# Building the destination one-hot matrix on the vector engine from a per-tile shifted iota, one two-input compare per half slot

A Trainium2 kernel in raw Bass, reviewed for correctness before it was run.

## The reference

~~~python
import numpy as np
import jax
import jax.numpy as jnp
def _softmax(x, axis=-1):
    return jax.nn.softmax(x, axis=axis)
def _gelu(x):
    return jax.nn.gelu(x, approximate=True)
def _silu(x):
    return jax.nn.silu(x)
def _sigmoid(x):
    return jax.nn.sigmoid(x)
def _layernorm(x, axis=-1, eps=1e-05):
    m = jnp.mean(x, axis=axis, keepdims=True)
    v = jnp.var(x, axis=axis, keepdims=True)
    return (x - m) / jnp.sqrt(v + eps)
def _scatter_add(tgt, idx, src, axis=0):
    return tgt.at[idx].add(src)
def _segment_sum(src, seg, n):
    return jax.ops.segment_sum(src, seg, n)
kernel_name = 'mk_gps_d1_gnn_r8_ee1035'
def setup_inputs(seed: int=0):
    np.random.seed(seed)
    _w = jnp.asarray
    def _rec_inputs():
        import jax
        import jax.numpy as jnp
        _gk = jax.random.key(seed)
        x = -0.0003713 + 1 * jax.random.normal(jax.random.fold_in(_gk, 1), (6250, 256), jnp.float32)
        src = jax.random.randint(jax.random.fold_in(_gk, 2), (200000,), 0, 6250, jnp.int32)
        dst = jnp.minimum((6250 * jax.random.uniform(jax.random.fold_in(_gk, 3), (200000,)) ** 2.0).astype(jnp.int32), 49999)
        _o = jnp.argsort(dst, stable=True)
        src = src[_o]
        dst = dst[_o]
        return (x, src, dst)
    x, src, dst = _rec_inputs()
    def _L0_gnn_setup():
        import jax, jax.numpy as jnp
        import numpy as np
        N_NODES = 6250
        N_EDGES = 100000
        FEATURES = 256
        HEADS = 8
        HEAD_DIM = FEATURES // HEADS
        LAYERS = 3
        NEG_SLOPE_ATTN = 0.2
        NEG_SLOPE_ACT = 0.01
        def _gat_layer(x, W, al, ar, b, src, dst, apply_act):
            h = (x @ W).reshape(N_NODES, HEADS, HEAD_DIM)
            el = jnp.einsum('nhd,hd->nh', h, al)
            er = jnp.einsum('nhd,hd->nh', h, ar)
            e = jax.nn.leaky_relu(el[src] + er[dst], negative_slope=NEG_SLOPE_ATTN)
            m = jax.ops.segment_max(e, dst, num_segments=N_NODES)
            ex = jnp.exp(e - m[dst])
            s = jax.ops.segment_sum(ex, dst, num_segments=N_NODES)
            a = ex / s[dst]
            msg = h[src] * a[:, :, None]
            out = jax.ops.segment_sum(msg, dst, num_segments=N_NODES)
            out = out + b.reshape(1, HEADS, HEAD_DIM)
            out = out.reshape(N_NODES, FEATURES)
            if apply_act:
                out = jax.nn.leaky_relu(out, negative_slope=NEG_SLOPE_ACT)
            return out
        key = jax.random.key(seed)
        ks = jax.random.split(key, 7)
        x = jax.random.normal(ks[0], (N_NODES, FEATURES), dtype=jnp.float32)
        src = jax.random.randint(ks[1], (N_EDGES,), 0, N_NODES, dtype=jnp.int32)
        dst = jax.random.randint(ks[2], (N_EDGES,), 0, N_NODES, dtype=jnp.int32)
        W = jax.random.normal(ks[3], (LAYERS, FEATURES, FEATURES), dtype=jnp.float32) / np.sqrt(FEATURES)
        al = jax.random.normal(ks[4], (LAYERS, HEADS, HEAD_DIM), dtype=jnp.float32) * 0.1
        ar = jax.random.normal(ks[5], (LAYERS, HEADS, HEAD_DIM), dtype=jnp.float32) * 0.1
        b = jnp.zeros((LAYERS, FEATURES), dtype=jnp.float32)
        return {'x': x, 'src': src, 'dst': dst, 'W': W, 'al': al, 'ar': ar, 'b': b}
    _L0_gnn_all = _L0_gnn_setup()
    _L0_gnn_in = {k: v for k, v in _L0_gnn_all.items() if k in ('W', 'al', 'ar', 'b')}
    del _L0_gnn_all
    def _L0_mix_setup():
        import jax, jax.numpy as jnp
        import numpy as np
        NUM_HEADS = 8
        key = jax.random.key(seed)
        ks = jax.random.split(key, 5)
        B, N, C = (8, 2048, 256)
        x = jax.random.normal(ks[0], (B, N, C), dtype=jnp.float32)
        Wq = jax.random.normal(ks[1], (C, C), dtype=jnp.float32) * 0.02
        Wkv = jax.random.normal(ks[2], (2 * C, C), dtype=jnp.float32) * 0.02
        Wproj = jax.random.normal(ks[3], (C, C), dtype=jnp.float32) * 0.02
        bproj = jnp.zeros((C,), dtype=jnp.float32)
        return {'x': x, 'Wq': Wq, 'Wkv': Wkv, 'Wproj': Wproj, 'bproj': bproj}
    _L0_mix_all = _L0_mix_setup()
    _L0_mix_in = {k: v for k, v in _L0_mix_all.items() if k in ('Wq', 'Wkv', 'Wproj', 'bproj')}
    del _L0_mix_all
    def _L0_ffn_setup():
        import jax, jax.numpy as jnp
        import numpy as np
        E = 8
        K = 2
        D = 256
        H = 512
        DOUT = 256
        EPS = 1e-05
        key = jax.random.key(seed)
        ks = jax.random.split(key, 9)
        s = 0.02
        return {'x': jax.random.normal(ks[0], (4, 1024, D), jnp.float32), 'gamma': 1.0 + 0.05 * jax.random.normal(ks[1], (D,), jnp.float32), 'beta': 0.05 * jax.random.normal(ks[2], (D,), jnp.float32), 'Wr': 0.01 * jax.random.normal(ks[3], (D, E), jnp.float32), 'br': jnp.zeros((E,), jnp.float32), 'W1': s * jax.random.normal(ks[4], (E, D, H), jnp.float32), 'b1': s * jax.random.normal(ks[5], (E, H), jnp.float32), 'W2': s * jax.random.normal(ks[6], (E, H, DOUT), jnp.float32), 'b2': s * jax.random.normal(ks[7], (E, DOUT), jnp.float32)}
    _L0_ffn_all = _L0_ffn_setup()
    _L0_ffn_in = {k: v for k, v in _L0_ffn_all.items() if k in ('gamma', 'beta', 'Wr', 'br', 'W1', 'b1', 'W2', 'b2')}
    del _L0_ffn_all
    return {'x': x, 'src': src, 'dst': dst, 'L0_gnn_W': _L0_gnn_in['W'], 'L0_gnn_al': _L0_gnn_in['al'], 'L0_gnn_ar': _L0_gnn_in['ar'], 'L0_gnn_b': _L0_gnn_in['b'], 'L0_mix_Wq': _L0_mix_in['Wq'], 'L0_mix_Wkv': _L0_mix_in['Wkv'], 'L0_mix_Wproj': _L0_mix_in['Wproj'], 'L0_mix_bproj': _L0_mix_in['bproj'], 'L0_ffn_gamma': _L0_ffn_in['gamma'], 'L0_ffn_beta': _L0_ffn_in['beta'], 'L0_ffn_Wr': _L0_ffn_in['Wr'], 'L0_ffn_br': _L0_ffn_in['br'], 'L0_ffn_W1': _L0_ffn_in['W1'], 'L0_ffn_b1': _L0_ffn_in['b1'], 'L0_ffn_W2': _L0_ffn_in['W2'], 'L0_ffn_b2': _L0_ffn_in['b2']}
def reference(x, src, dst, L0_gnn_W, L0_gnn_al, L0_gnn_ar, L0_gnn_b, L0_mix_Wq, L0_mix_Wkv, L0_mix_Wproj, L0_mix_bproj, L0_ffn_gamma, L0_ffn_beta, L0_ffn_Wr, L0_ffn_br, L0_ffn_W1, L0_ffn_b1, L0_ffn_W2, L0_ffn_b2):
    import jax
    import jax.numpy as jnp
    def _L0_gnn_ref(x, src, dst, W, al, ar, b):
        import jax, jax.numpy as jnp
        import numpy as np
        N_NODES = 6250
        N_EDGES = 100000
        FEATURES = 256
        HEADS = 8
        HEAD_DIM = FEATURES // HEADS
        LAYERS = 3
        NEG_SLOPE_ATTN = 0.2
        NEG_SLOPE_ACT = 0.01
        def _gat_layer(x, W, al, ar, b, src, dst, apply_act):
            h = (x @ W).reshape(N_NODES, HEADS, HEAD_DIM)
            el = jnp.einsum('nhd,hd->nh', h, al)
            er = jnp.einsum('nhd,hd->nh', h, ar)
            e = jax.nn.leaky_relu(el[src] + er[dst], negative_slope=NEG_SLOPE_ATTN)
            m = jax.ops.segment_max(e, dst, num_segments=N_NODES)
            ex = jnp.exp(e - m[dst])
            s = jax.ops.segment_sum(ex, dst, num_segments=N_NODES)
            a = ex / s[dst]
            msg = h[src] * a[:, :, None]
            out = jax.ops.segment_sum(msg, dst, num_segments=N_NODES)
            out = out + b.reshape(1, HEADS, HEAD_DIM)
            out = out.reshape(N_NODES, FEATURES)
            if apply_act:
                out = jax.nn.leaky_relu(out, negative_slope=NEG_SLOPE_ACT)
            return out
        for i in range(LAYERS):
            x = _gat_layer(x, W[i], al[i], ar[i], b[i], src, dst, apply_act=i + 1 < LAYERS)
        return x
    def _L0_mix_ref(x, Wq, Wkv, Wproj, bproj):
        import jax, jax.numpy as jnp
        import numpy as np
        NUM_HEADS = 8
        B, N, C = x.shape
        h = NUM_HEADS
        d = C // h
        q = jnp.einsum('bnc,oc->bno', x, Wq).reshape(B, N, h, d).transpose(0, 2, 1, 3)
        kv = jnp.einsum('bnc,oc->bno', x, Wkv).reshape(B, N, 2, h, d)
        k = kv[:, :, 0].transpose(0, 2, 1, 3)
        v = kv[:, :, 1].transpose(0, 2, 1, 3)
        q = jax.nn.elu(q) + 1.0
        k = jax.nn.elu(k) + 1.0
        k_sum = k.sum(axis=2)
        D_inv = 1.0 / jnp.maximum(jnp.einsum('bhnd,bhd->bhn', q, k_sum), 1e-06)
        context = jnp.einsum('bhnd,bhne->bhde', k, v)
        attn = jnp.einsum('bhnd,bhde->bhne', q, context) * D_inv[..., None]
        out = attn.transpose(0, 2, 1, 3).reshape(B, N, C)
        out = jnp.einsum('bnc,oc->bno', out, Wproj) + bproj
        return out
    def _L0_ffn_ref(x, gamma, beta, Wr, br, W1, b1, W2, b2):
        import jax, jax.numpy as jnp
        import numpy as np
        E = 8
        K = 2
        D = 256
        H = 512
        DOUT = 256
        EPS = 1e-05
        mu = jnp.mean(x, axis=-1, keepdims=True)
        var = jnp.mean(jnp.square(x - mu), axis=-1, keepdims=True)
        xn = (x - mu) * jax.lax.rsqrt(var + EPS) * gamma + beta
        logits = jnp.einsum('bsd,de->bse', xn, Wr) + br
        top_vals, top_idx = jax.lax.top_k(logits, K)
        w = jax.nn.softmax(top_vals, axis=-1)
        w_full = jnp.einsum('bsk,bske->bse', w, jax.nn.one_hot(top_idx, E, dtype=w.dtype))
        y = jnp.zeros(x.shape[:-1] + (DOUT,), x.dtype)
        for e in range(E):
            h = jax.nn.gelu(jnp.einsum('bsd,dh->bsh', xn, W1[e]) + b1[e], approximate=False)
            y_e = jnp.einsum('bsh,hd->bsd', h, W2[e]) + b2[e]
            y = y + y_e * w_full[..., e, None]
        return y
    xn = _layernorm(x, axis=-1)
    x = x + _L0_gnn_ref(xn, src, dst, L0_gnn_W, L0_gnn_al, L0_gnn_ar, L0_gnn_b) + _L0_mix_ref(xn[None], L0_mix_Wq, L0_mix_Wkv, L0_mix_Wproj, L0_mix_bproj)[0]
    x = x + _L0_ffn_ref(_layernorm(x, axis=-1)[None], L0_ffn_gamma, L0_ffn_beta, L0_ffn_Wr, L0_ffn_br, L0_ffn_W1, L0_ffn_b1, L0_ffn_W2, L0_ffn_b2)[0]
    return x
_drawn_inputs = setup_inputs
def setup_inputs(seed=0):
    import zlib
    import numpy as np
    out = dict(_drawn_inputs(seed))
    spreads = {'L0_gnn_b': (0.0, 0.1), 'L0_mix_bproj': (0.0, 0.1), 'L0_ffn_br': (0.0, 0.1)}
    factors = {'L0_gnn_ar': 8.0,
     'L0_mix_Wq': 8.0,
     'L0_mix_Wkv': 8.0,
     'L0_mix_Wproj': 8.0,
     'L0_ffn_gamma': 6.063,
     'L0_ffn_beta': 4.857,
     'L0_ffn_b1': 8.0,
     'L0_ffn_b2': 4.323}
    for name, (base, spread) in spreads.items():
        noise = np.random.default_rng([zlib.crc32(name.encode()), seed]).standard_normal(out[name].shape)
        drawn = base * np.exp(spread * noise) if base else spread * noise
        out[name] = jnp.asarray(drawn.astype(out[name].dtype))
    for name, factor in factors.items():
        out[name] = (out[name] * factor).astype(out[name].dtype)
    return out
~~~

## The kernel before

This version passed the check below.

Parts that the change does not touch are left out, as marked.

~~~python
import numpy as np
import concourse.bass as bass
from concourse import mybir
from contextlib import ExitStack
F32 = mybir.dt.float32
BF16 = mybir.dt.bfloat16
I32 = mybir.dt.int32
U32 = mybir.dt.uint32
U16 = mybir.dt.uint16
ALU = mybir.AluOpType
ACT = mybir.ActivationFunctionType
AX = mybir.AxisListType
P = 128
N = 6250
E = 200000
C = 256
H = 8
D = C // H
LAYERS = 3
NT = -(-N // P)
NP = NT * P
CH = 4
SLOT = CH * P
RING = 4
LEAST = 5
CTL = 9
THIRD = 21846
CELL = 64
SHIFT = (SLOT // CELL).bit_length() - 1
CELLS = 32
EP = CELLS * CELL * P
NO_NODE = 65535
BIG = 4096
EXT = C + 3 * H
MSG = H * (D + 1)
ROW = MSG + 2 * H
UV = 2 * H
EXPERTS = 8
HID = 512
HB = HID // P
SLOPE = 0.2
LEAK = 0.01
EPS = 1e-5
R_LOGIT, R_MAX, R_INDEX, R_D, R_T, R_W12, R_W = 0, 8, 16, 24, 28, 32, 40
SAFE = 60.0
LOW = -1e30
K_ID, K_IOTA, K_BASE, K_VALID, K_CELL, K_CINV, K_TRI, K_LAST, K_MASK, K_ONE, K_NODE = (
# ... lines 48 to 50 left out
K_PREV = K_NODE + NT + 1
K_NEXT = K_PREV + NT
K_ALL = K_NEXT + NT
# ... lines 54 to 58 left out
    k[:, K_BASE:K_VALID] = P * np.arange(NT + 1)
    k[:, K_VALID:K_CELL] = p + P * np.arange(NT) < N
    cell = p * CELLS + np.arange(CELLS)
    k[:, K_CELL:K_CINV] = cell + 1
    k[:, K_CINV:K_TRI] = BIG - cell
    k[:, K_TRI:K_LAST] = p < np.arange(NT)
    k[:, K_LAST] = np.arange(P) == NT - 1
    k[:, K_MASK:K_ONE] = p // D == np.arange(P) // D
    k[:, K_ONE:K_NODE] = 1
    k[:, K_NODE:K_PREV] = p + P * np.arange(NT + 1)
    k[:, K_PREV:K_NEXT] = p == np.arange(NT) - 1
    k[:, K_NEXT:] = p == np.arange(NT) + 1
    return k
def build(nc, a, out):
    es = ExitStack()
    with es:
        def sb(name, shape, dt=F32):
            return es.enter_context(nc.sbuf_tensor(name, shape, dt))
        def sem(name):
            return es.enter_context(nc.semaphore(name))
        table = [nc.dram_tensor(f"table{l}", (NP, ROW), F32).ap() for l in range(LAYERS)]
        xnT_d = nc.dram_tensor("xnT_d", (NT, P, C), F32).ap()
        qT_d = nc.dram_tensor("qT_d", (NT, P, C), F32).ap()
        ctl_d = nc.dram_tensor("ctl_d", (NT, CTL), I32).ap()
        dst16_d = nc.dram_tensor("dst16_d", (EP,), U16).ap()
        kc = sb("kc", [P, K_ALL])
        ident, iota = kc[:, K_ID:K_IOTA], kc[:, K_IOTA:K_BASE]
        ones = kc[:, K_ONE:K_ONE + P]
        node = kc[:, K_NODE:K_PREV]
        base, valid = kc[:, K_BASE:K_VALID], kc[:, K_VALID:K_CELL]
        res = sb("res", [P, NT, C])
        wext = sb("wext", [P, LAYERS, 2, EXT])
        b_bc = sb("b_bc", [P, LAYERS, C])
        bproj = sb("bproj", [P, C])
        wqT = sb("wqT", [P, 2, C])
        wkvT = sb("wkvT", [P, 2, 2 * C])
        wpT = sb("wpT", [P, 2, C])
        w1 = sb("w1", [P, EXPERTS, 2, HID])
        w2 = sb("w2", [P, EXPERTS, HB, C])
        b1 = sb("b1", [P, EXPERTS * HB])
        b2 = sb("b2", [EXPERTS, C])
        wr = sb("wr", [P, 2, EXPERTS])
        gb = sb("gb", [P, 4])
        br = sb("br", [P, EXPERTS])
        eler = sb("eler", [P, NT, 3 * H])
        uv = sb("uv", [P, NT, UV])
        uvb = sb("uvb", [P, 3, NT + 1, UV], BF16)
        meta = sb("meta", [P, RING, CH, 2], I32)
        dstb = sb("dstb", [P, RING, SLOT], U16)
        base_i = sb("base_i", [P, NT + 1], I32)
        gat = sb("gat", [P, RING, CH, ROW])
        dl = sb("dl", [P, CH])
        sel = sb("sel", [P, CH, P])
        selT = sb("selT", [P, SLOT], BF16)
        lg2 = sb("lg2", [P, CH, UV])
        lg = sb("lg", [P, CH, H])
        ex = sb("ex", [P, CH, H])
        msg = sb("msg", [P, CH, MSG])
        zb = sb("zb", [P, MSG], BF16)
        ctl = sb("ctl", [1, NT, CTL], I32)
        small = sb("small", [P, 512])
        ismall = sb("ismall", [P, 64], I32)
        mv = sb("mv", [P, NT, 2])
        bst = sb("bst", [P, 7, 6])
        bag = sb("bag", [P, 7, 2])
        rstd = sb("rstd", [P, NT])
        deviate = sb("deviate", [P, 1])[:]
        warm = sb("warm", [P, 2])
        xn = sb("xn", [P, 2, C])
        xT = sb("xT", [P, 2, 2, P])
        hrow = sb("hrow", [P, 2, ROW])
        rec = sb("rec", [P, H])
        region = sb("region", [P, 3584])
        dcell = region[:, 0:CELLS * CELL].bitcast(I32).rearrange("p (a b) -> p a b", b=CELL)
        albc = region[:, 2048:2048 + LAYERS * C].rearrange("p (l c) -> p l c", c=C)
        arbc = region[:, 2816:2816 + LAYERS * C].rearrange("p (l c) -> p l c", c=C)
        d16 = msg[:, :, :].rearrange("p c m -> p (c m)")[:, 0:EP // P // 2].bitcast(U16)
        hit = gat[:, :, :, :].rearrange("p a b c -> p (a b c)")
        xnTs = region[:, 0:256].rearrange("p (b n) -> p b n", b=2)
        span_flag = ismall[0:1, 8:9]
        seg = msg[:, :, :].rearrange("p c m -> p (c m)")[:, 0:H * P].rearrange("p (h n) -> p h n", h=H)
        neg = region[:, 256:768]
        epos = region[:, 768:1280]
        kq = region[:, 1280:1792]
        vx = region[:, 1792:1792 + C + 1]
        ctxm = region[:, 2060:2316].rearrange("p (b n) -> p b n", b=2)
        ksx = region[:, 2316:2572].rearrange("p (b n) -> p b n", b=2)
        qTs = region[:, 2572:2828].rearrange("p (b n) -> p b n", b=2)
        den = region[:, 2828:3084]
        ats = region[:, 3084:3340]
        gT = region[:, 0:1024].rearrange("p (s b n) -> p s b n", s=2, b=HB)
        yacc = region[:, 1024:1536].rearrange("p (s c) -> p s c", s=2)
        rt = region[:, 1536:1600]
        wT = region[0:EXPERTS, 1700:1828]
        mi8 = region[:, 1830:1838].bitcast(U32)
        def by_head(x):
            return x.rearrange("p (h d) -> p h d", h=H)
        bank = [es.enter_context(nc.psum_tensor(f"bank{i}", [P, 512], F32)) for i in range(8)]
        acc = bank[0]
# ... lines 158 to 184 left out
        extremes, extremesT, spread, spread_done, span_ready, uvb_ready, slot_taken, seg_taken, round_taken = map(
            sem, ("extremes", "extremesT", "spread", "spread_done", "span_ready", "uvb_ready", "slot_taken", "seg_taken", "round_taken"))
        slot_in = [[sem(f"slot_in{l}_{r}") for r in range(RING)] for l in range(LAYERS)]
        xnT_in, mix_psum, neg_ready, exp_ready, v_ready, kq_ready, mix_free, q_out, ctx_done, ctx_ready = map(
            sem, ("xnT_in", "mix_psum", "neg_ready", "exp_ready", "v_ready", "kq_ready", "mix_free", "q_out",
# ... lines 190 to 196 left out
        ROWS = [[16 * (NT // 2 + 2), 16 * (NT // 2 + 1)]] + [[16 * (NT + 1), 0]] * (LAYERS - 1)
        LATE = 12
        HALF = CH // 2
        AHEAD = 2 * RING
        block = es.enter_context(nc.Block())
        def tile_slots(eng, T):
            row = ctl[0:1, bass.ds(T, 1), 2:8].rearrange("a b c -> a (b c)")
            _, values = nc.values_load_multi_w_load_instructions(row, engines=[eng.engine], min_val=0, max_val=TOTAL_MAX)
            return values
        def tile_loads(eng, T):
            row = ctl[0:1, bass.ds(T, 1), 0:5].rearrange("a b c -> a (b c)")
            _, values = nc.values_load_multi_w_load_instructions(row, engines=[eng.engine], min_val=0, max_val=EP - SLOT)
            return values
        def ring_rounds(eng):
            return eng.value_load(ctl[0:1, 0:1, 8:9].rearrange("a b c -> a (b c)"), min_val=NT // RING, max_val=TOTAL_MAX // RING)
        def exact_asked(eng, l):
            eng.wait_ge(ctl_in, 16)
            eng.wait_ge(span_ready, l + 1)
            return eng.value_load(span_flag, min_val=0, max_val=1)
        SLOTS_MAX = EP // SLOT + RING
        TOTAL_MAX = NT * SLOTS_MAX
        @block.sync
        def _(sp):
# ... lines 220 to 222 left out
            for l in range(LAYERS):
                sp.dma_start(wext[:, l, :, 0:C], a["W"][l].rearrange("(k p) c -> p k c", p=P)).then_inc(w_in, 16)
            sp.dma_start(albc, a["al"].rearrange("(a l) c -> a l c", a=1).to_broadcast([P, LAYERS, C])).then_inc(w_in, 16)
            sp.dma_start(arbc, a["ar"].rearrange("(a l) c -> a l c", a=1).to_broadcast([P, LAYERS, C])).then_inc(w_in, 16)
            for dst, src in ((b_bc[:], a["b"].rearrange("(a l) c -> a l c", a=1).to_broadcast([P, LAYERS, C])),
                             (bproj[:], a["bproj"].rearrange("(a c) -> a c", a=1).to_broadcast([P, C])),
                             (br[:], a["br"].rearrange("(a c) -> a c", a=1).to_broadcast([P, EXPERTS])),
                             (wqT[:], a["wqT"].rearrange("(k p) c -> p k c", p=P)),
                             (wkvT[:], a["wkvT"].rearrange("(k p) c -> p k c", p=P)),
# ... lines 232 to 243 left out
            def first_store(T, b):
                sp.wait_ge(xT_ready, T + 1)
                sp.dma_start(xnT_d[bass.ds(T, 1), :, :].rearrange("a p c -> (a p) c"),
                             xT[:, b, :, :].rearrange("p a b -> p (a b)")).then_inc(xT_out[b], 16)
                sp.wait_ge(hp_free[0], T + 3)
                sp.dma_start(table[0][bass.ds(T * P, P), :], hrow[:, b, :]).then_inc(row_out[0][b], 16)
            first_store(0, 0)
            with sp.Fori(0, NT // 2) as i:
# ... lines 252 to 255 left out
            for l in range(LAYERS):
# ... lines 257 to 259 left out
                with sp.If(exact_asked(sp, l) > 0), sp.Fori(0, NT) as T:
                    start, _, last, shift, first = tile_loads(sp, T)
                    with sp.Fori(first, last + 1) as g:
                        sp.wait_ge(seg_free[l], g + shift + 1)
                        sp.sem_inc(seg_taken, 1)
                        sp.dma_start(meta[:, 0, :, :].rearrange("p c w -> p (c w)"),
                                     a["edges"][bass.ds(2 * edges_of(g, start, first), SLOT * 2)].rearrange("(p f) -> p f", p=P)
                                     ).then_inc(seg_meta[l], 16)
                with sp.Fori(0, NT) as T:
                    start, unshared, last, shift, first = tile_loads(sp, T)
                    with sp.Fori(unshared, last + 1) as g:
                        edge = edges_of(g, start, first)
                        r = g % RING
                        sp.wait_ge(msg_ready[l], 2 * (g + shift) + 2)
                        sp.sem_inc(slot_taken, 1)
                        sp.dma_start(meta[:, bass.ds(r, 1), :, :].rearrange("p a c w -> p (a c w)"),
                                     a["edges"][bass.ds(2 * edge, SLOT * 2)].rearrange("(p f) -> p f", p=P)).then_inc(meta_in[l], 16)
                        sp.dma_start(dstb[:, bass.ds(r, 1), :].rearrange("p a e -> p (a e)"),
                                     dst16_d[bass.ds(edge, SLOT)].rearrange("(a e) -> a e", a=1).to_broadcast([P, SLOT])
                                     ).then_inc(dst_in[l], 16)
                        sp.wait_ge(meta_in[l], 16 * (g + 1))
# ... lines 281 to 285 left out
        def _(pool):
# ... lines 287 to 290 left out
            for l in range(LAYERS):
                def gather_row(r, c, s_done):
                    pool.indirect_dma_start(gat[:, r, c, :], None, table[l],
                                            bass.IndirectOffsetOnAxis(meta[:, r, c, 0:1].bitcast(U32), 0)
                                            ).then_inc(s_done, 16)
                def announce(r, turn):
# ... lines 297 to 311 left out
                with pool.Fori(0, rounds) as i:
                    for j in range(RING):
                        r = (j + 1) % RING
                        pool.wait_ge(meta_ready[l], RING * i + j + 2)
                        pool.sem_inc(round_taken, 1)
                        for c in range(CH):
# ... lines 318 to 322 left out
        def _(act):
            def row_copy(T, b, l, turn, psum):
# ... lines 325 to 327 left out
                act.activation(hrow[:, b, MSG:ROW], psum[:, C:C + UV], ACT.Copy)
                act.activation(eler[:, bass.ds(T, 1), :].rearrange("p a c -> p (a c)"), psum[:, C:EXT], ACT.Copy).then_inc(hp_free[l], 1)
            for b in range(2):
                act.sem_inc(row_out[0][b], 16)
# ... lines 332 to 369 left out
            def store_tile(T):
                act.wait_ge(f_acc, T + 1)
                act.wait_ge(f_out, 16 * (T + 2))
                act.dma_start(out[bass.ds(T * P, P), :], yacc[:, bass.ds(T % 2, 1), :].rearrange("p a c -> p (a c)")
                              ).then_inc(f_out, 16)
            for l in range(LAYERS):
# ... lines 376 to 391 left out
                def next_rows(T):
                    row_copy(T, 0, l + 1, T + 1, hp)
                    act.drain()
                    act.dma_start(table[l + 1][bass.ds(T * P, P), :], hrow[:, 0, :]).then_inc(row_out[l + 1][0], 16)
                def pairs(T, after):
                    last, shift, first, end1, end2, _ = tile_slots(act, T)
# ... lines 398 to 411 left out
                def tile(T, previous):
                    def after(part):
# ... lines 414 to 429 left out
                        if part == 4 and l == 0:
                            act.wait_ge(kq_ready, T + 1)
                            act.dma_start(qT_d[bass.ds(T, 1), :, :].rearrange("a p c -> (a p) c"), kq[:, C:2 * C]).then_inc(q_out, 16)
                    pairs(T, after)
                def experts(part, T, following, done, paired):
# ... lines 435 to 462 left out
                def load_input(T):
                    act.dma_start(xnTs.rearrange("p b n -> p (b n)"),
                                  xnT_d[bass.ds(T, 1), :, :].rearrange("a p c -> (a p) c")).then_inc(xnT_in, 16)
                def load_queries(T):
                    act.dma_start(qTs.rearrange("p b n -> p (b n)"),
                                  qT_d[bass.ds(T, 1), :, :].rearrange("a p c -> (a p) c")).then_inc(qT_in, 16)
                if l == 0:
                    act.activation(warm[:, 0:1], zb[:, 0:1], ACT.Copy)
# ... lines 471 to 500 left out
        def _(dve):
# ... lines 502 to 506 left out
            for src, at in ((albc, C), (arbc, C + UV)):
                for l in range(LAYERS):
                    dve_v.tensor_tensor(hv[:, l], wext[:, l, :, 0:C], src[:, l:l + 1, :].to_broadcast([P, 2, C]), ALU.mult)
                dve.drain()
                dve_v.tensor_reduce(wflat[:, :, at:at + H], hr, AX.X, ALU.add)
                dve.drain()
            dve_v.tensor_scalar(wflat[:, :, C + H:C + UV], wflat[:, :, C:C + H], SLOPE, None, ALU.mult).then_inc(ext_ready, 1)
            def norm_stats(src, to):
                with dve.Fori(0, NT // 7) as i:
# ... lines 516 to 518 left out
                    for j in range(7):
                        dve_v.bn_aggr(bag[:, j, :], bst[:, j, :])
                    dve.drain()
                    dve_v.tensor_copy(to[:, bass.ds(7 * i, 7), :], bag[:])
                    dve.drain()
            def res_tile(T):
                return res[:, bass.ds(T, 1), :].rearrange("p a c -> p (a c)")
            dve.wait_ge(x_in, 16)
            dve.wait_ge(k_in, 16)
            norm_stats(lambda i, j: res_tile(7 * i + j), mv)
            dve_v.tensor_scalar(rstd[:], mv[:, :, 1], EPS, None, ALU.add).then_inc(var_ready, 1)
            dve.wait_ge(d_in, 16)
            lo, hi = small[:, 0:CELLS], small[:, 32:32 + CELLS]
            dve_v.tensor_reduce(lo, dcell, AX.X, ALU.min)
            dve_v.tensor_reduce(hi, dcell, AX.X, ALU.max)
            top = small[:, 64:64 + NT]
            dve_v.tensor_scalar(top, base[:, 0:NT], float(P - 1), None, ALU.add)
            dve.drain()
            NC = NT * CELLS
            h1 = hit[:, 0:NC].rearrange("p (t c) -> p t c", t=NT)
            h2 = hit[:, NC:2 * NC].rearrange("p (t c) -> p t c", t=NT)
            cells = [P, NT, CELLS]
            dve_v.tensor_tensor(h1, lo.unsqueeze(1).to_broadcast(cells), top.unsqueeze(2).to_broadcast(cells), ALU.is_le)
            dve_v.tensor_tensor(h2, hi.unsqueeze(1).to_broadcast(cells), base[:, 0:NT].unsqueeze(2).to_broadcast(cells), ALU.is_ge)
            dve.drain()
            dve_v.tensor_tensor(h1, h1, h2, ALU.mult)
            dve.drain()
            fl = small[:, 128:128 + 2 * NT].rearrange("p (w t) -> p w t", w=2)
            for w, at in ((0, K_CELL), (1, K_CINV)):
                dve_v.tensor_tensor(h2, h1, kc[:, at:at + CELLS].unsqueeze(1).to_broadcast(cells), ALU.mult)
                dve.drain()
                dve_v.tensor_reduce(fl[:, w, :], h2, AX.X, ALU.max)
                dve.drain()
            dve.sem_inc(flags_ready, 1)
            dve.wait_ge(flagsT_ready, 1)
            lf = small[:, 240:244]
            dve_v.tensor_reduce(lf[0:NT, 0:1], tp[0:NT, 0:P], AX.X, ALU.max)
            dve_v.tensor_reduce(lf[0:NT, 1:2], tp[0:NT, P:2 * P], AX.X, ALU.max)
            dve.drain()
            dve_v.tensor_scalar(lf[0:NT, 0:1], lf[0:NT, 0:1], 1.0, None, ALU.max)
            dve_v.tensor_scalar(lf[0:NT, 1:2], lf[0:NT, 1:2], -1.0, float(BIG), ALU.mult, ALU.add)
            dve.drain()
            dve_v.tensor_scalar(lf[0:NT, 2:3], lf[0:NT, 0:1], -1.0, None, ALU.add)
            dve.drain()
            dve_v.tensor_tensor(lf[0:NT, 1:2], lf[0:NT, 1:2], lf[0:NT, 2:3], ALU.min)
            dve.drain()
            dve_v.tensor_scalar(d16.rearrange("p (s c q) -> p s c q", c=CH, q=P),
                                dcell.rearrange("p a b -> p (a b)").rearrange("p (s q c) -> p s c q", c=CH, q=P),
                                float(NO_NODE), None, ALU.min).then_inc(d16_ready, 1)
            dve_v.tensor_copy(base_i[:], base)
            dve_v.tensor_copy(ismall[0:NT, 0:1], lf[0:NT, 1:2])
            dve_v.tensor_copy(ismall[0:NT, 1:2], lf[0:NT, 2:3])
            dve.drain()
            for at in range(2):
                dve_v.tensor_scalar(ismall[0:NT, 2 + at:3 + at], ismall[0:NT, at:at + 1], SHIFT, None, ALU.logical_shift_right)
            dve.drain()
            span = small[:, 236:256]
            low, high, end, held, rows, share, ring, last = (span[0:NT, at:at + 1] for at in range(8))
            dve_v.tensor_copy(span[0:NT, 0:2], ismall[0:NT, 2:4])
            dve.drain()
            dve_v.tensor_tensor(held, high, low, ALU.subtract)
            dve.drain()
            dve_v.tensor_scalar(held, held, 1.0, float(LEAST), ALU.add, ALU.max)
            dve.drain()
            dve_v.tensor_tensor(end, low, held, ALU.add).then_inc(ranges_ready, 1)
            dve.wait_ge(prev_ready, 1)
            dve_v.tensor_scalar(rows, low, 1.0, None, ALU.add)
            dve.drain()
            dve_v.tensor_tensor(share, rows, tp[0:NT, 258:259], ALU.is_equal)
            dve.drain()
            dve_v.tensor_tensor(rows, held, share, ALU.subtract).then_inc(slots_ready, 1)
            dve.wait_ge(sums_ready, 1)
            out_ctl = ismall[0:NT, 16:16 + CTL]
            pairs_before, slots_before, slots_all, share_next = (tp[0:NT, at:at + 1] for at in (260, 261, 264, 268))
            dve_v.tensor_tensor(ring, slots_before, share, ALU.subtract)
            dve_v.tensor_scalar(ismall[0:NT, 4:5], slots_all, -1.0, float(RING * TOTAL_MAX + 1), ALU.mult, ALU.add)
            dve_v.tensor_scalar(ismall[0:NT, 5:6], slots_all, float(RING - 2), None, ALU.add)
            dve.drain()
            dve_v.tensor_scalar(ismall[0:NT, 4:5], ismall[0:NT, 4:5], RING - 1, None, ALU.bitwise_and)
            dve_v.tensor_scalar(out_ctl[:, 8:9], ismall[0:NT, 5:6], RING.bit_length() - 1, None, ALU.logical_shift_right)
            dve.drain()
            pad = span[0:NT, 8:9]
            dve_v.tensor_copy(pad, ismall[0:NT, 4:5])
            dve.drain()
            dve_v.tensor_tensor(pad, pad, kc[0:NT, K_LAST:K_LAST + 1], ALU.mult)
            dve.drain()
            dve_v.tensor_tensor(held, held, pad, ALU.add)
            dve.drain()
            dve_v.tensor_tensor(last, ring, held, ALU.add)
            for j in range(2):
                dve_v.tensor_scalar(ismall[0:NT, 6 + j:7 + j], held, float(j - 2), float(THIRD), ALU.add, ALU.mult)
            dve.drain()
            dve_v.tensor_scalar(ismall[0:NT, 6:8], ismall[0:NT, 6:8], 16, None, ALU.logical_shift_right)
            dve_v.tensor_scalar(out_ctl[:, 0:1], low, float(SLOT), None, ALU.mult)
            dve_v.tensor_tensor(out_ctl[:, 1:2], ring, share, ALU.add)
            dve_v.tensor_scalar(out_ctl[:, 2:3], last, -1.0, None, ALU.add)
            dve_v.tensor_tensor(out_ctl[:, 3:4], pairs_before, ring, ALU.subtract)
            dve_v.tensor_copy(out_ctl[:, 4:5], ring)
            dve_v.tensor_tensor(out_ctl[:, 7:8], last, share_next, ALU.subtract)
# ... lines 618 to 631 left out
            def first(T, b):
                dve.wait_ge(xn_free, T + 1)
                dve_v.tensor_scalar(xn[:, b, :], res_tile(T), mv[:, bass.ds(T, 1), 0:1].rearrange("p a b -> p (a b)"),
                                    rstd[:, bass.ds(T, 1)], ALU.subtract, ALU.mult).then_inc(xn_ready, 1)
            first(0, 0)
            with dve.Fori(0, NT // 2) as i:
# ... lines 638 to 655 left out
            def weights(T):
# ... lines 657 to 661 left out
                dve.drain()
                dve_v.tensor_scalar(wf, iota[:, 0:EXPERTS], i8[:, 0:1], w12[:, 0:1], ALU.is_equal, ALU.mult)
                dve_v.tensor_scalar(tmp, iota[:, 0:EXPERTS], i8[:, 1:2], w12[:, 1:2], ALU.is_equal, ALU.mult)
                dve.drain()
                dve_v.tensor_tensor(wf, wf, tmp, ALU.add).then_inc(f_w, 1)
                dve.drain()
            def out_tile(T):
                return yacc[:, bass.ds(T % 2, 1), :].rearrange("p a c -> p (a c)")
            def gather_expert(T, e):
                dve.wait_ge(f_y, EXPERTS * T + e + 1)
# ... lines 672 to 700 left out
            def exact_maxima(l):
                dve.sem_inc(seg_free[l], 1)
                with dve.If(exact_asked(dve, l) > 0), dve.Fori(0, NT) as T:
                    last, shift, first, _, _, _ = tile_slots(dve, T)
                    dve_v.memset(seg, LOW)
                    with dve.Fori(first, last + 1) as g:
                        dve.wait_ge(seg_rows[l], 16 * CH * (g + shift + 1))
                        dve_v.tensor_scalar(dl[:], meta[:, 0, :, 1:2].rearrange("p c w -> p (c w)"),
                                            base[:, bass.ds(T, 1)], None, ALU.subtract)
                        dve.drain()
                        for c in range(CH):
                            dve_v.tensor_scalar(sel[:, c, :], iota, dl[:, c:c + 1], LOW, ALU.not_equal, ALU.mult)
                        dve.drain()
                        for c in range(CH):
                            for h in range(H):
                                dve_v.scalar_tensor_tensor(seg[:, h, :], sel[:, c, :], gat[:, 0, c, MSG + h:MSG + h + 1],
                                                           seg[:, h, :], ALU.add, ALU.max)
                            dve.drain()
# ... lines 719 to 724 left out
                    dve.drain()
                    dve_v.tensor_copy(uv[:, bass.ds(T, 1), 0:H].rearrange("p a h -> p (a h)"), small[:, 96:96 + H])
                    dve.drain()
            def reference_logits(l):
# ... lines 729 to 744 left out
                dve_v.tensor_tensor(small[:, 80:80 + H], small[:, 64:64 + H], small[:, 64 + H:80], ALU.add)
                dve_v.tensor_copy(uv[:, :, 0:H], small[:, 64:64 + H].unsqueeze(1).to_broadcast([P, NT, H]))
                dve.drain()
                dve_v.tensor_reduce(small[:, 88:89], small[:, 80:80 + H], AX.X, ALU.max)
# ... lines 749 to 760 left out
                dve.drain()
                dve_v.tensor_tensor(u, er, c, ALU.subtract)
                dve_v.tensor_scalar(v, er, SLOPE, None, ALU.mult)
                dve.drain()
                dve_v.tensor_tensor(v, v, c, ALU.subtract)
                dve.drain()
                flat = uv[:, :, :].rearrange("p t c -> p (t c)")
                rest = hit[:, 1024:1024 + NT * UV]
                part = [uvb[:, i, 0:NT, :].rearrange("p t c -> p (t c)") for i in range(3)]
                dve_v.tensor_copy(part[0], flat)
                dve.drain()
                dve_v.tensor_tensor(rest, flat, part[0], ALU.subtract)
                dve.drain()
                dve_v.tensor_copy(part[1], rest)
                dve.drain()
                dve_v.tensor_tensor(rest, rest, part[1], ALU.subtract)
                dve.drain()
                dve_v.tensor_copy(part[2], rest).then_inc(uvb_ready, 1)
            dve_v.memset(uvb[:, :, NT, :], 0.0)
            for l in range(LAYERS):
                dve.wait_ge(hp_free[l], NT + (2 if l == 0 else 1))
                reference_logits(l)
                dve.drain()
                dve.sem_inc(msg_ready[l], AHEAD)
                dve.sem_inc(agg_done[l], 2)
                dve.sem_inc(acc_free[l], 1)
                dve.wait_ge(ctl_in, 16)
                if l == 1:
                    dve.sem_inc(o_free, 1)
                if l == 0:
                    dve.wait_ge(late_in, 16 * LATE)
                    dve_v.tensor_tensor(b_bc[:, 2, :], b_bc[:, 2, :], bproj[:], ALU.add)
                def selectT(g, T):
                    dve.wait_ge(meta_ready[l], g + 1)
                    dve_v.tensor_scalar(selT[:], dstb[:, bass.ds(g % RING, 1), :].rearrange("p a e -> p (a e)"),
                                        node[:, bass.ds(T, 1)], None, ALU.is_equal).then_inc(selT_ready[l], 1)
                selectT(0, 0)
                def rows_of(g):
                    return gat[:, bass.ds(g % RING, 1), :, :].rearrange("p a c w -> p (a c) w")
                def logits(T, g, n, g_next, T_next):
                    dve.wait_ge(uv_ready[l], n + 1)
                    dve.wait_ge(gathered[l], g + 1)
                    dve_v.tensor_tensor(lg2[:], rows_of(g)[:, :, MSG:ROW],
                                        uv_p[:, 0:CH * UV].rearrange("p (c w) -> p c w", w=UV), ALU.add)
                    dve.drain()
                    dve_v.tensor_tensor(lg[:], lg2[:, :, 0:H], lg2[:, :, H:UV], ALU.max).then_inc(logit_ready[l], 1)
                    selectT(g_next, T_next)
                    for h in range(2):
                        dve.wait_ge(agg_done[l], 2 * n + h + 1)
                        for c in range(h * HALF, (h + 1) * HALF):
                            dve_v.tensor_scalar(sel[:, c, :], iota, base_i[:, bass.ds(T, 1)],
                                                meta[:, bass.ds(g % RING, 1), c, 1:2].rearrange("p a w -> p (a w)"),
                                                ALU.add, ALU.is_equal)
                def messages(g, n):
                    dve.wait_ge(ex_ready[l], n + 1)
                    for h in range(2):
                        cs = slice(h * HALF, (h + 1) * HALF)
                        dve_v.tensor_tensor(
                            msg[:, cs, :].rearrange("p c (h d) -> p c h d", h=H),
                            rows_of(g)[:, cs, 0:MSG].rearrange("p c (h d) -> p c h d", h=H),
                            ex_p[:, cs, :].unsqueeze(3).to_broadcast([P, HALF, H, D + 1]), ALU.mult).then_inc(msg_ready[l], 1)
                xo = xn[:, 0, :]
                def divide(T):
                    dve.wait_ge(acc_done[l], T + 1)
                    dve_v.tensor_scalar(rec[:], by_head(acc[:, 0:MSG])[:, :, D], 1e-37, None, ALU.max)
                    dve.drain()
                    dve_v.reciprocal(rec[:], rec[:])
                    dve.drain()
                    dve_v.tensor_tensor(by_head(xo), by_head(acc[:, 0:MSG])[:, :, 0:D],
                                        rec[:].unsqueeze(2).to_broadcast([P, H, D]), ALU.mult).then_inc(acc_free[l], 1)
                def activate(T):
                    dve.drain()
                    dve_v.tensor_tensor(xo, xo, b_bc[:, l, :], ALU.add)
                    dve.drain()
                    if l + 1 < LAYERS:
                        dve_v.scalar_tensor_tensor(xo, xo, LEAK, xo, ALU.mult, ALU.max).then_inc(xo_ready[l], 1)
                    else:
                        dve_v.tensor_tensor(res_tile(T), res_tile(T), xo, ALU.add)
                        dve.drain()
                        dve_v.bn_stats(bst[:, 0, :], res_tile(T))
                        dve.drain()
                        dve_v.bn_aggr(bag[:, 0, :], bst[:, 0, :])
                        dve.drain()
                        dve_v.tensor_scalar(deviate, bag[:, 0, 1:2], 1.0 + EPS, EPS * EPS, ALU.mult, ALU.add).then_inc(f_var, 1)
                def pairs(T, previous, after):
                    last, shift, first, end1, end2, g_next = tile_slots(dve, T)
                    logits(T, first, first + shift, first + 1, T)
                    if previous is not None:
                        divide(previous)
                    messages(first, first + shift)
                    if previous is not None:
                        activate(previous)
                    after(0)
                    for part, (begin, end) in enumerate(((first + 1, end1), (end1, end2), (end2, last))):
                        with dve.Fori(begin, end) as g:
                            logits(T, g, g + shift, g + 1, T)
                            messages(g, g + shift)
                        after(1 + part)
                    logits(T, last, last + shift, g_next, T + 1)
                    messages(last, last + shift)
                    after(4)
                def attend(T):
                    dve.wait_ge(at_psum, T + 1)
                    dve_v.tensor_scalar(den, bank[5][:, C:2 * C], 1e-6, None, ALU.max)
                    dve.drain()
                    dve_v.reciprocal(den, den)
                    dve.drain()
                    dve_v.tensor_tensor(ats, bank[5][:, 0:C], den, ALU.mult).then_inc(ats_ready, 1)
                def attended(T):
                    dve.wait_ge(o_psum, T + 1)
                    dve_v.tensor_tensor(res_tile(T), res_tile(T), bank[6][:, 0:C], ALU.add).then_inc(o_free, 1)
                def tile(T, previous):
                    def after(part):
                        if l == 0 and part == 2:
                            dve.wait_ge(v_ready, T + 1)
                            dve_v.tensor_scalar(neg[:, 0:C], bank[5][:, 0:C], 0.0, None, ALU.min)
                            dve_v.tensor_scalar(neg[:, C:2 * C], q_psum, 0.0, None, ALU.min).then_inc(neg_ready, 1)
                        if l == 0 and part == 3:
                            dve.wait_ge(mix_free, T + 1)
                            dve.wait_ge(q_out, 16 * (T + 1))
                            dve.wait_ge(exp_ready, T + 1)
                            dve_v.tensor_copy(vx[:, C:C + 1], valid[:, bass.ds(T, 1)])
                            dve_v.scalar_tensor_tensor(kq[:, 0:C], bank[5][:, 0:C], 0.0, epos[:, 0:C], ALU.max, ALU.add)
                            dve_v.scalar_tensor_tensor(kq[:, C:2 * C], q_psum, 0.0, epos[:, C:2 * C], ALU.max, ALU.add).then_inc(kq_ready, 1)
                        if l == 1 and part == 1 and previous is not None:
                            attended(previous)
                        if l == 1 and part == 2:
                            attend(T)
                    pairs(T, previous, after)
                if l + 1 < LAYERS:
                    tile(0, None)
                    with dve.Fori(1, NT) as T:
                        tile(T, T - 1)
                    divide(NT - 1)
                    activate(NT - 1)
                    if l == 1:
# ... lines 897 to 928 left out
        def _(pe):
# ... lines 930 to 1015 left out
            for l in range(LAYERS):
# ... lines 1017 to 1020 left out
                def prepare(n, T):
                    pe.wait_ge(selT_ready[l], n + 1)
                    for c in range(CH):
                        for part in range(3):
                            last = pe.matmul(uv_p[:, c * UV:(c + 1) * UV], selT[:, c * P:(c + 1) * P],
                                             uvb[:, part, bass.ds(T, 1), :].rearrange("p a b -> p (a b)"),
                                             start=(part == 0), stop=(part == 2))
                    last.then_inc(uv_ready[l], 1)
# ... lines 1029 to 1040 left out
                def aggregate(n):
                    for h in range(2):
                        pe.wait_ge(msg_ready[l], 2 * n + (AHEAD + h + 1))
                        for c in range(h * HALF, (h + 1) * HALF):
                            last = pe.matmul(acc[:, 0:MSG], sel[:, c, :], msg[:, c, :], start=False, stop=False)
                        last.then_inc(agg_done[l], 1)
                def pairs(T, after):
# ... lines 1048 to 1126 left out
def kernel(**inputs):
# ... lines 1128 to 1146 left out
    for name, array in named.items():
        arrays[f"in_{name}"] = np.ascontiguousarray(array)
        aps[name] = nc.dram_tensor(f"in_{name}", array.shape, mybir.dt.from_np(array.dtype), kind="ExternalInput").ap()
    out = nc.dram_tensor("out_x", (NP, C), F32, kind="ExternalOutput").ap()
# ... lines 1151 to 1155 left out
~~~

## The change

The aggregation needs, for every edge in a slot, a one-hot row that says which of the tile's 128 nodes is its destination. The old code built each 128-edge chunk with a `tensor_scalar` that added the tile's base to `iota` and compared with the edge's destination. The new code computes the shifted iota once per node tile into `iota_t`, then compares it with broadcast destinations for two chunks in a single `tensor_tensor`. This halves the instructions that build `sel` and removes the int32 copy of the bases.

~~~diff
--- before.py
+++ after.py
@@ -104,9 +104,9 @@
         uv = sb("uv", [P, NT, UV])
         uvb = sb("uvb", [P, 3, NT + 1, UV], BF16)
         meta = sb("meta", [P, RING, CH, 2], I32)
         dstb = sb("dstb", [P, RING, SLOT], U16)
-        base_i = sb("base_i", [P, NT + 1], I32)
+        iota_t = sb("iota_t", [P, P])
         gat = sb("gat", [P, RING, CH, ROW])
         dl = sb("dl", [P, CH])
         sel = sb("sel", [P, CH, P])
         selT = sb("selT", [P, SLOT], BF16)
@@ -564,9 +564,8 @@
             dve.drain()
             dve_v.tensor_scalar(d16.rearrange("p (s c q) -> p s c q", c=CH, q=P),
                                 dcell.rearrange("p a b -> p (a b)").rearrange("p (s q c) -> p s c q", c=CH, q=P),
                                 float(NO_NODE), None, ALU.min).then_inc(d16_ready, 1)
-            dve_v.tensor_copy(base_i[:], base)
             dve_v.tensor_copy(ismall[0:NT, 0:1], lf[0:NT, 1:2])
             dve_v.tensor_copy(ismall[0:NT, 1:2], lf[0:NT, 2:3])
             dve.drain()
             for at in range(2):
@@ -806,12 +805,12 @@
                     dve_v.tensor_tensor(lg[:], lg2[:, :, 0:H], lg2[:, :, H:UV], ALU.max).then_inc(logit_ready[l], 1)
                     selectT(g_next, T_next)
                     for h in range(2):
                         dve.wait_ge(agg_done[l], 2 * n + h + 1)
-                        for c in range(h * HALF, (h + 1) * HALF):
-                            dve_v.tensor_scalar(sel[:, c, :], iota, base_i[:, bass.ds(T, 1)],
-                                                meta[:, bass.ds(g % RING, 1), c, 1:2].rearrange("p a w -> p (a w)"),
-                                                ALU.add, ALU.is_equal)
+                        cs = slice(h * HALF, (h + 1) * HALF)
+                        dve_v.tensor_tensor(sel[:, cs, :], iota_t[:].unsqueeze(1).to_broadcast([P, HALF, P]),
+                                            meta[:, bass.ds(g % RING, 1), cs, 1:2].rearrange("p a c w -> p (a c) w").to_broadcast([P, HALF, P]),
+                                            ALU.is_equal)
                 def messages(g, n):
                     dve.wait_ge(ex_ready[l], n + 1)
                     for h in range(2):
                         cs = slice(h * HALF, (h + 1) * HALF)
@@ -843,8 +842,9 @@
                         dve.drain()
                         dve_v.tensor_scalar(deviate, bag[:, 0, 1:2], 1.0 + EPS, EPS * EPS, ALU.mult, ALU.add).then_inc(f_var, 1)
                 def pairs(T, previous, after):
                     last, shift, first, end1, end2, g_next = tile_slots(dve, T)
+                    dve_v.tensor_scalar(iota_t[:], iota, base[:, bass.ds(T, 1)], None, ALU.add)
                     logits(T, first, first + shift, first + 1, T)
                     if previous is not None:
                         divide(previous)
                     messages(first, first + shift)
~~~

## The check

The check is the build for the chip, then a run in the instruction-level simulator with its race detector on. The run must end, and the outputs must be finite and agree with the reference within bounds. The ways it can end:

A. it passes
B. a data race: two accesses to the same memory (SBUF, PSUM or DRAM) that nothing orders, a PSUM bank conflict among them
C. a semaphore race: a wait that different increments can meet, or an increment or clear that is not ordered with a wait and can change what the wait sees
D. deadlock or hang: instructions wait on each other for ever, whether the build finds the cycle, the simulator stops, or the run times out
E. NaN or inf turns up in an output or on the way
F. wrong values: finite, but they differ from the reference by more than the check allows
G. a read of memory that was never written or still holds another tile's data, or an access out of bounds
H. the build refuses the kernel: no space, an operand or instruction that the hardware rules do not allow, or a check of the builder such as low-precision accumulation
I. the chip stops the program with an error

## The review, before the run

**Values.** The old expression was `(iota + base_i[T]) == dst`. The new one is `iota_t == dst` with `iota_t = iota + base[:, T]`. VectorE computes in fp32. Node ids reach 49·128 − 1 = 6271, far below 2^24, so both sides are exact. Any padding destination is converted to fp32 as before. All four chunks of `sel` are still covered by `cs` = 0:2 and 2:4.

**Which tile.** Each `logits` call shown inside `pairs(T, …)` passes the same T for `sel`. Only `selectT` receives `T + 1`, and it uses `node`, not `iota_t`. One `iota_t` per `pairs` call is therefore enough. A slot shared by two tiles is processed again under the next tile's `iota_t`.

**Read after write on `iota_t`.** It is written right after `tile_slots`. The first reader is the `sel` compare in `logits(T, first, …)`. Between them stand the `lg2` add and its `dve.drain()`, so the write has retired.

**Write after read on `iota_t`.** This place deserves the least trust. The last readers for tile T are the two `sel` compares in `logits(T, last, …)`. Two `msg` multiplies, the loop edge and register loads follow, then the write for T+1.
- No drain stands between them in the lines shown. The `ex_ready` wait covers only `logit_ready`, which is raised before `sel`.
- Only the vector engine touches the buffer, and its queue is strict FIFO. The later instruction's output cannot overtake the input stream of a compare three vector instructions earlier.
- The VectorE page measures stale data for same-engine read-after-write, which is the opposite hazard. A detector that demanded completion for this order too would report it.

**`sel`.** Each half is still written after `agg_done[l] >= 2*n + h + 1`, so PE has finished the previous use. PE reads it after `msg_ready`, raised by a later vector instruction. Neither wait nor count changes: AHEAD = 8, and two increments per slot on each semaphore.

**`meta`.** The compare now streams destinations as a tensor instead of a pointer scalar, still from slot `g % RING`. Within a layer's slot loop, SP reloads a ring slot only after `msg_ready`, raised by the later multiplies. The order is the same as before.

**Shapes.** `meta[:, ds, cs, 1:2]` is [P,1,2,1]. Merging `(a c)` with a = 1 gives [P,2,1] with step 2, broadcast to [P,2,128]. The merge of a size-one dim with a non-matching stride has a precedent in `uv[:, bass.ds(T, 1), 0:H].rearrange("p a h -> p (a h)")`. `iota_t[:].unsqueeze(1).to_broadcast` matches the `lo.unsqueeze(1)` pattern. Each operand has two free dims, fewer than the `messages` multiply uses.

**Dtypes.** The inputs are fp32 and int32, the output fp32, the op arithmetic `is_equal`. Mixed input dtypes already occur in `tensor_tensor(rest, flat, part[0], …)`, fp32 with bf16. An int32 stream is already used in the `dl` subtraction. The exact pair fp32/int32 in one `tensor_tensor` has no precedent in the lines shown, so a small refusal risk remains. The rule that two pointer scalars share a dtype, which forced `base_i`, no longer applies.

**Start quadrants.** Both inputs start at partition 0, so the two-quadrant hang cannot arise.

**Space.** `base_i` took 200 bytes per partition and `iota_t` takes 512. Summing the visible tensors gives about 208.4 kB before and 208.7 kB after, against about 213.0 kB usable (208 KiB, the Trainium skill's SBUF page). Alignment padding fits in the rest.

**Leftovers and initialisation.** No use of `base_i` remains in the visible code. `base` has NT+1 columns and T stays at or below 48. `kc` is loaded before any of this, by `dve.wait_ge(k_in, 16)`. `iota_t` is fully written before its first read. Semaphores and loop trips are untouched, so no new deadlock path appears.

Chances: A 0.69, B 0.16, C 0.01, D 0.01, E 0.01, F 0.03, G 0.01, H 0.07, I 0.01.

Forecast: A

## The result

The version failed with a data race.

~~~text
RaceCondition: Single-core race (core 0)
WRITE(iota_t) without proper synchronization with prior op READ(iota_t) which is DVE instruction #644, but this WRITE is only synchronized with DVE instructions through #641.
Prior Instruction I-3783 : DVE TensorTensor out=[dt.float32@sel_set+256:[[512, 128], [1, 256]]] in=[dt.float32@iota_t_set:[[128, 128], [0, 2], [1, 128]], dt.int32@meta_set:R[DVE_tmp_3788][[32, 128], [2, 2], [0, 128]]] op=AluOpType.is_equal 
Current Instruction I-3871 : DVE TensorScalarPtr out=[dt.float32@iota_t_set:[[128, 128], [1, 128]]] in=[dt.float32@kc_set+128:[[873, 128], [1, 128]], dt.float32@kc_set:R[DVE_tmp_3876][[873, 128], [1, 1]]] op0=AluOpType.add reverse0=False op1=AluOpType.bypass reverse1=False apply_transpose=False is_tensor_scalar_addr=False is_scalar_tensor_tensor=False is_tensor_tensor_scan=False negate_second_output=False 
~~~

## The repair

A later version passed the same check. Against the failing version:

~~~diff
--- before.py
+++ after.py
@@ -790,26 +790,29 @@
                     dve.wait_ge(late_in, 16 * LATE)
                     dve_v.tensor_tensor(b_bc[:, 2, :], b_bc[:, 2, :], bproj[:], ALU.add)
                 def selectT(g, T):
                     dve.wait_ge(meta_ready[l], g + 1)
                     dve_v.tensor_scalar(selT[:], dstb[:, bass.ds(g % RING, 1), :].rearrange("p a e -> p (a e)"),
                                         node[:, bass.ds(T, 1)], None, ALU.is_equal).then_inc(selT_ready[l], 1)
                 selectT(0, 0)
                 def rows_of(g):
                     return gat[:, bass.ds(g % RING, 1), :, :].rearrange("p a c w -> p (a c) w")
-                def logits(T, g, n, g_next, T_next):
+                def logits(T, g, n, g_next, T_next, opening=False):
                     dve.wait_ge(uv_ready[l], n + 1)
                     dve.wait_ge(gathered[l], g + 1)
                     dve_v.tensor_tensor(lg2[:], rows_of(g)[:, :, MSG:ROW],
                                         uv_p[:, 0:CH * UV].rearrange("p (c w) -> p c w", w=UV), ALU.add)
                     dve.drain()
                     dve_v.tensor_tensor(lg[:], lg2[:, :, 0:H], lg2[:, :, H:UV], ALU.max).then_inc(logit_ready[l], 1)
                     selectT(g_next, T_next)
+                    if opening:
+                        dve_v.tensor_scalar(iota_t[:], iota, base[:, bass.ds(T, 1)], None, ALU.add)
+                        dve.drain()
                     for h in range(2):
                         dve.wait_ge(agg_done[l], 2 * n + h + 1)
                         cs = slice(h * HALF, (h + 1) * HALF)
                         dve_v.tensor_tensor(sel[:, cs, :], iota_t[:].unsqueeze(1).to_broadcast([P, HALF, P]),
                                             meta[:, bass.ds(g % RING, 1), cs, 1:2].rearrange("p a c w -> p (a c) w").to_broadcast([P, HALF, P]),
                                             ALU.is_equal)
                 def messages(g, n):
                     dve.wait_ge(ex_ready[l], n + 1)
                     for h in range(2):
@@ -837,20 +840,19 @@
                         dve_v.tensor_tensor(res_tile(T), res_tile(T), xo, ALU.add)
                         dve.drain()
                         dve_v.bn_stats(bst[:, 0, :], res_tile(T))
                         dve.drain()
                         dve_v.bn_aggr(bag[:, 0, :], bst[:, 0, :])
                         dve.drain()
                         dve_v.tensor_scalar(deviate, bag[:, 0, 1:2], 1.0 + EPS, EPS * EPS, ALU.mult, ALU.add).then_inc(f_var, 1)
                 def pairs(T, previous, after):
                     last, shift, first, end1, end2, g_next = tile_slots(dve, T)
-                    dve_v.tensor_scalar(iota_t[:], iota, base[:, bass.ds(T, 1)], None, ALU.add)
-                    logits(T, first, first + shift, first + 1, T)
+                    logits(T, first, first + shift, first + 1, T, True)
                     if previous is not None:
                         divide(previous)
                     messages(first, first + shift)
                     if previous is not None:
                         activate(previous)
                     after(0)
                     for part, (begin, end) in enumerate(((first + 1, end1), (end1, end2), (end2, last))):
                         with dve.Fori(begin, end) as g:
                             logits(T, g, g + shift, g + 1, T)
~~~

## Which parts matter

Each of these was run through the same check:

- only the part of the repair at lines 799 to 799 (from `def logits(T, g, n, g_next, T_next):`) of the failing version: failed with a data race, as before
- the repair without its part at lines 807 to 807 (from `for h in range(2):`) of the failing version: read memory that it had not written, or went out of bounds ("RuntimeError: Attempt to read data for sbuf tensor iota_t (id: 26) accessed memory that's uninitialized")
- the repair without its part at lines 846 to 847 (from `dve_v.tensor_scalar(iota_t[:], iota, base[:, bass.ds(T, 1)], None, ALU`) of the failing version: failed with a data race, as before

## Why

The fault is the new write in `pairs`, `dve_v.tensor_scalar(iota_t[:], iota, base[:, bass.ds(T, 1)], None, ALU.add)`, and the place where it stands. It overwrites one buffer once per tile. Nothing that the race detector accepts says that the previous tile's last read of that buffer has finished. The old `base_i` was written once and never again, so the hazard arrived with the change.

The tail of a tile issues, on the vector engine:

1. the `lg2` add, then `dve.drain()`;
2. the `lg` maximum, which raises `logit_ready`;
3. the `selT` compare;
4. the two `sel` compares, both reading `iota_t`;
5. after `dve.wait_ge(ex_ready[l], n + 1)`, the two `msg` multiplies;
6. the next `pairs` call and the write of `iota_t`.

The message fits this list. The prior read is the compare with `sel_set+256`. Each chunk of `sel` is 128 elements, so offset 256 is the second half, and that instruction is #644. Counting back over the data instructions gives #643 for the first half, #642 for `selT` and #641 for the `lg` maximum.

"Only synchronized with DVE instructions through #641" is thus what the `ex_ready` wait provides: ScalarE answers `logit_ready`, and #641 raised it. The ScalarE code is among the lines left out, so this chain is inferred from the semaphore names and the matching number. Neither compare carries an increment. No drain stands between #644 and the write, so issue order is all that separates them.

The repair moves the write inside the first `logits` of a tile, after `selectT(g_next, T_next)`. It now comes after the `dve.drain()` that follows the `lg2` add. That drain retires the previous tile's compares and both multiplies before `iota_t` is rewritten. This is a real ordering, not a silenced check.

The new `dve.drain()` behind the write serves the other direction. In the failing version the `lg2` drain separated the write from the compares that read it. After the move it no longer does, so some ordering is needed there, and the repair adds a drain. No run shows the repair without that drain.

None of the partial repairs that were run passed:

- The `opening=False` parameter alone leaves the write where it was, and the race stays.
- Without the inserted block, the old write is gone and nothing replaces it. The compares then read `iota_t` uninitialised.
- Without the part in `pairs`, the old write remains and `opening` is never true, so the inserted block does nothing and the race stays.

The parameter and the `True` argument only limit the write to one per tile. The operands, shapes and dtypes of the compare are untouched by the repair.

A smaller alternative is one `dve.drain()` directly before the original write in `pairs` (not run). The existing drain in `logits` would still cover the read after the write.

The evidence does not settle whether the moved write would pass without its own drain.

## On a chip

Harm on a chip looks unlikely but is not shown either way. VectorE's queue is strict FIFO, and two multiplies stand between the compare and the write, so the write would have to overtake reads issued three instructions earlier. The Trainium skill's page "VectorE: DVE Perf Modes" measures stale data for an unsynchronised read after a write on the same engine and gives no measurement of a write in one instruction after a read in an earlier one.

## The review in hindsight

The review named the exact place and hazard but chose A, with 0.16 on B. It wrote that "No drain stands between them", that "The `ex_ready` wait covers only `logit_ready`, which is raised before `sel`", and that "A detector that demanded completion for this order too would report it."

The step that went wrong was resting the forecast on "Only the vector engine touches the buffer, and its queue is strict FIFO." The sentence is not refuted, but it argues about the hardware, while the check includes a race detector. Forecasting A meant taking it as likely, without testing it against the code, that the detector accepts issue order on one engine for a write after a read.

The surrounding code gave a hint. In the visible slot loop, vector-engine buffers that are read and later rewritten on that engine have a cover. `lg2` is read by the maximum that raises `logit_ready`, and the `ex_ready` wait comes before its next write. `rec` is read in `divide`, and `activate` opens with `dve.drain()` before the next `divide`. `iota_t` had neither. The review had already found that no wait or drain shown retires the second `sel` compare before the rewrite; set beside this hint, that should have moved the forecast to B.

The checks of values, shapes, mixed dtypes and space agree with the repaired version, which keeps the same compare and passes.

## What to carry to other kernels

When a constant operand becomes a buffer rewritten once per loop trip, find its last reader and name the wait or drain that retires that reader before the rewrite. This race detector did not accept issue order on one engine as that cover, even with two instructions in between. Check which instruction raises the semaphore being relied on: a wait answered by an earlier instruction says nothing about reads issued after it. Moving the write behind an existing drain can close the hazard, but then check again what orders the write before its first reader.
